# A change to a kernel

A Trainium2 kernel in Tile for eight cores. Each change is traced through the code before it is run; then its result is given, and at the end why.

## The reference

~~~python
import numpy as np
import jax
import jax.numpy as jnp
def _softmax(x, axis=-1):
    return jax.nn.softmax(x, axis=axis)
def _gelu(x):
    return jax.nn.gelu(x, approximate=True)
def _silu(x):
    return jax.nn.silu(x)
def _sigmoid(x):
    return jax.nn.sigmoid(x)
def _layernorm(x, axis=-1, eps=1e-5):
    m = jnp.mean(x, axis=axis, keepdims=True)
    v = jnp.var(x, axis=axis, keepdims=True)
    return (x - m) / jnp.sqrt(v + eps)
def _scatter_add(tgt, idx, src, axis=0):
    return tgt.at[idx].add(src)
def _segment_sum(src, seg, n):
    return jax.ops.segment_sum(src, seg, n)
kernel_name = 'mk_adj_resnorm_d1_adj_1024_4cbaf3'
def setup_float32(seed: int = 0):
    np.random.seed(seed)
    _w = jnp.asarray
    def _rec_inputs():
        import jax
        import jax.numpy as jnp
        _gk = jax.random.key(0)
        x = -0.0002928 + 1 * jax.random.normal(jax.random.fold_in(_gk, 1), (4096, 1024), jnp.float32)
        _w = (1.0 + jnp.arange(4096, dtype=jnp.float32)) ** -0.5
        _w = _w / _w.mean()
        _pij = jnp.clip(0.0078125 * _w[:, None] * _w[None, :], 0.0, 1.0)
        _a = jax.random.uniform(jax.random.fold_in(_gk, 2), (4096, 4096)) < _pij
        _af = _a.astype(jnp.float32)
        adj = _af
        return x, adj
    x, adj = _rec_inputs()
    def _L0_gnn_setup():
        import jax, jax.numpy as jnp
        import numpy as np
        N = 4096
        D_IN = 1024
        H = 16
        DH = D_IN // H
        ALPHA = 0.2
        MASK_VAL = -65500.0
        key = jax.random.key(0)
        ks = jax.random.split(key, 7)
        x = jax.random.normal(ks[0], (N, D_IN), dtype=jnp.float32)
        adj = jax.random.randint(ks[1], (N, N), 0, 2).astype(jnp.float32)
        s = 1.0 / np.sqrt(D_IN)
        W_seq = jax.random.normal(ks[2], (D_IN, D_IN), dtype=jnp.float32) * s
        a1 = jax.random.normal(ks[3], (DH,), dtype=jnp.float32) / np.sqrt(DH)
        a2 = jax.random.normal(ks[4], (DH,), dtype=jnp.float32) / np.sqrt(DH)
        W_out = jax.random.normal(ks[5], (D_IN, D_IN), dtype=jnp.float32) * s
        b_out = jax.random.normal(ks[6], (D_IN,), dtype=jnp.float32) * 0.01
        return {'x': x, 'adj': adj, 'W_seq': W_seq, 'a1': a1, 'a2': a2, 'W_out': W_out, 'b_out': b_out}
    _L0_gnn_all = _L0_gnn_setup()
    _L0_gnn_in = {k: v for k, v in _L0_gnn_all.items() if k in ('W_seq', 'a1', 'a2', 'W_out', 'b_out', )}
    del _L0_gnn_all
    return {
        "x": x,
        "adj": adj,
        "L0_gnn_W_seq": _L0_gnn_in["W_seq"],
        "L0_gnn_a1": _L0_gnn_in["a1"],
        "L0_gnn_a2": _L0_gnn_in["a2"],
        "L0_gnn_W_out": _L0_gnn_in["W_out"],
        "L0_gnn_b_out": _L0_gnn_in["b_out"],
    }
def reference_float32(x, adj, L0_gnn_W_seq, L0_gnn_a1, L0_gnn_a2, L0_gnn_W_out, L0_gnn_b_out):
    import jax
    import jax.numpy as jnp
    def _L0_gnn_ref(x, adj, W_seq, a1, a2, W_out, b_out):
        import jax, jax.numpy as jnp
        import numpy as np
        N = 4096
        D_IN = 1024
        H = 16
        DH = D_IN // H
        ALPHA = 0.2
        MASK_VAL = -65500.0
        seq = (x @ W_seq).reshape(N, H, DH)
        score1 = jnp.einsum('nhd,d->hn', seq, a1)
        score2 = jnp.einsum('nhd,d->hn', seq, a2)
        scores = score1[:, :, None] + score2[:, None, :]
        scores = jax.nn.leaky_relu(scores, negative_slope=ALPHA)
        scores = scores + (1.0 - adj)[None, :, :] * MASK_VAL
        attn = jax.nn.softmax(scores, axis=-1)
        hidden = jnp.einsum('hij,jhd->ihd', attn, seq).reshape(N, D_IN)
        hidden = hidden @ W_out + b_out
        return jax.nn.elu(hidden)
    x = _layernorm(x + _L0_gnn_ref(x, adj, L0_gnn_W_seq, L0_gnn_a1, L0_gnn_a2, L0_gnn_W_out, L0_gnn_b_out), axis=-1)
    return x
_drawn_inputs = setup_float32
def setup_float32(seed=0):
    import zlib
    import numpy as np
    out = dict(_drawn_inputs(seed))
    spreads = {}
    factors = {'L0_gnn_b_out': 6.155}
    for name, (base, spread) in spreads.items():
        noise = np.random.default_rng([zlib.crc32(name.encode()), seed]).standard_normal(out[name].shape)
        drawn = base * np.exp(spread * noise) if base else spread * noise
        out[name] = jnp.asarray(drawn.astype(out[name].dtype))
    for name, factor in factors.items():
        out[name] = (out[name] * factor).astype(out[name].dtype)
    return out
def setup_inputs():
    return {k: jnp.asarray(v).astype(jnp.bfloat16) for k, v in setup_float32(0).items()}
def reference(**inputs):
    out = reference_float32(**{k: v.astype(jnp.float32) for k, v in inputs.items()})
    return jax.tree.map(lambda v: v.astype(jnp.bfloat16), out)
~~~

## The kernel

This version passes the check below.

~~~python
from contextlib import ExitStack
from concourse import bass, mybir
from concourse import replica_groups as RG
from concourse.libnrt import PhysicalAddress, get_dma_mask_from_physical
from concourse.masks import make_identity
A = mybir.ActivationFunctionType
O = mybir.AluOpType
AX = mybir.AxisListType
BF = mybir.dt.bfloat16
F32 = mybir.dt.float32
P = 128
H = 16
DH = 64
E1 = 65
NG = 4
HG = H // NG
VW = HG * E1
GW = 4 * (VW + HG) + 2 * (VW + HG)
def input_shard_spec():
    return {"adj": (("core_a", "core_b", "hbm"), None)}
def kernel(tc, ins, outs):
    nc = tc.nc
    x, adj = ins["x"], ins["adj"]
    wseq, wout = ins["L0_gnn_W_seq"], ins["L0_gnn_W_out"]
    a1, a2, bout = ins["L0_gnn_a1"], ins["L0_gnn_a2"], ins["L0_gnn_b_out"]
    out = outs[0]
    groups = [list(range(8))]
    es = ExitStack()
    with es:
        keep = es.enter_context(tc.sbuf_pool(name="keep", bufs=1))
        ident = keep.tile([P, P], BF, name="ident")
        make_identity(nc, ident[:])
        xs = keep.tile([P, 4, 1024], BF, name="xs")
        bo = keep.tile([1, 1024], BF, name="bo")
        ones = keep.tile([1, P], BF, name="ones")
        R16 = keep.tile([P, 4, H], BF, name="R16")
        s1k = keep.tile([P, 4, H], F32, name="s1k")
        hidT = keep.tile([P, 8, 512], BF, name="hidT")
        adjD = keep.tile([P, 4, 5, 512], BF, name="adjD")
        adjX = keep.tile([P, 4, 3, 512], BF, name="adjX")
        An = keep.tile([P, 4, 4, 3, P], BF, name="An")
        Vs = [keep.tile([P, 8, GW], BF, name=f"V{g}") for g in range(NG)]
        rpool = es.enter_context(tc.sbuf_pool(name="rpool", bufs=3))
        psR = es.enter_context(tc.psum_pool(name="psR", bufs=1))
        nc.vector.memset(ones[:], 1.0)
        def vviews(g):
            full = Vs[g][:]
            V = full[:, :, 0:4 * VW].rearrange("p r (t h e) -> p r t h e", t=4, e=E1)
            o = 4 * VW
            C = full[:, :, o:o + 4 * HG].rearrange("p r (t h) -> p r t h", t=4)
            o += 4 * HG
            nC = full[:, :, o:o + 2 * HG].rearrange("p r (t h) -> p r t h", t=2)
            o += 2 * HG
            Vp = full[:, :, o:o + 2 * VW].rearrange("p r (t h e) -> p r t h e", t=2, e=E1)
            return V, C, nC, Vp
        def make_R(h):
            pr = psR.tile([P, 512], F32, name="pr")
            for t in range(4):
                nc.tensor.matmul(pr[:, t * P:(t + 1) * P], R16[:, t, h:h + 1].broadcast_to([P, P]), ident[:], start=True, stop=True)
            rb = rpool.tile([P, 512], BF, name="rb")
            nc.scalar.copy(rb[:], pr[:])
            return rb
        with (
            tc.sbuf_pool(name="pre", bufs=1) as pre,
            tc.sbuf_pool(name="prew", bufs=2) as prew,
            tc.psum_pool(name="psT", bufs=3) as psT,
            tc.psum_pool(name="psS", bufs=3) as psS,
        ):
            av = pre.tile([P, 2, DH], BF, name="av")
            xT = pre.tile([P, 8, 512], BF, name="xT")
            wv = wseq.rearrange("(k p) c -> p k c", p=P)
            pid = nc.sync.partition_id()
            Wg = []
            for g in range(NG):
                w_t = prew.tile([P, 8, 256], BF, name="w_t")
                nc.scalar.dma_start(out=w_t[:], in_=wv[:, :, g * 256:(g + 1) * 256])
                Wg.append(w_t)
                if g == 0:
                    nc.scalar.dma_start(out=av[:, 0, :], in_=a1[None, :].broadcast_to([P, DH]))
                    nc.scalar.dma_start(out=av[:, 1, :], in_=a2[None, :].broadcast_to([P, DH]))
            for t in range(4):
                nc.sync.dma_start(out=xs[:, t, :], in_=x[bass.ds(pid * 512 + t * P, P), :])
            adv = adj.rearrange("(t p) (q c) -> p t q c", p=P, q=4)
            stg = []
            for q in range(4):
                st = prew.tile([P, 4, 5, P], BF, name="stg")
                nc.sync.dma_start(out=An[:, :, q, 0:2, :].rearrange("p t j c -> p t (j c)"), in_=adv[:, :, q, 0:256])
                nc.sync.dma_start(out=st[:, :, 0:2, :].rearrange("p t j c -> p t (j c)"), in_=adv[:, :, q, 256:512])
                nc.sync.dma_start(out=An[:, :, q, 2, :], in_=adv[:, :, q, 512:640])
                nc.sync.dma_start(out=st[:, :, 2:5, :].rearrange("p t j c -> p t (j c)"), in_=adv[:, :, q, 640:1024])
                stg.append(st)
            nc.sync.dma_start(out=bo[:], in_=bout[None, :])
            for t in range(4):
                pt = psT.tile([P, 8, P], BF, name="pt")
                for k in range(8):
                    nc.tensor.transpose(pt[:, k, :], xs[:, t, k * P:(k + 1) * P], ident[:])
                if t % 2:
                    nc.scalar.copy(xT[:, :, t * P:(t + 1) * P], pt[:])
                else:
                    nc.vector.tensor_copy(xT[:, :, t * P:(t + 1) * P], pt[:])
            incs = []
            with tc.collective(replica_groups=groups, shared_outs=[v[:] for v in Vs], sems=NG) as cc:
                for g in range(NG):
                    mine = pre.tile([P, GW], BF, name=f"mine{g}")
                    Vm = mine[:, 0:4 * VW].rearrange("p (t h e) -> p t h e", t=4, e=E1)
                    o = 4 * VW
                    Cm = mine[:, o:o + 4 * HG].rearrange("p (t h) -> p t h", t=4)
                    o += 4 * HG
                    nCm = mine[:, o:o + 2 * HG].rearrange("p (t h) -> p t h", t=2)
                    o += 2 * HG
                    Vp = mine[:, o:o + 2 * VW].rearrange("p (t h e) -> p t h e", t=2, e=E1)
                    pss = []
                    for th in range(2):
                        ps = psS.tile([P, 2, HG, DH], F32, name="ps")
                        pss.append(ps)
                        for t2 in range(2):
                            t = th * 2 + t2
                            for k in range(8):
                                nc.tensor.matmul(
                                    ps[:, t2].rearrange("p h e -> p (h e)"), xT[:, k, t * P:(t + 1) * P],
                                    Wg[g][:, k, :], start=(k == 0), stop=(k == 7))
                    for w in (1, 0):
                        for th in range(2):
                            ps = pss[th]
                            tsl = slice(th * 2, th * 2 + 2)
                            psf = ps[:].rearrange("p t h e -> p (t h) e")
                            tmp = prew.tile([P, 2 * HG, DH], F32, name="tmp")
                            nc.vector.tensor_tensor(tmp[:], psf, av[:, w:w + 1, :].broadcast_to([P, 2 * HG, DH]), op=O.mult)
                            if w == 0:
                                s1v = s1k[:, tsl, g * HG:(g + 1) * HG]
                                nc.vector.tensor_reduce(out=s1v, in_=tmp[:].rearrange("p (t h) e -> p t h e", t=2), op=O.add, axis=AX.X)
                                nc.scalar.activation(R16[:, tsl, g * HG:(g + 1) * HG], s1v, A.Exp, scale=0.8)
                                continue
                            s2 = prew.tile([P, 2, HG], F32, name="s2")
                            Bf = prew.tile([P, 2, HG], F32, name="Bf")
                            nc.vector.tensor_reduce(out=s2[:].rearrange("p t h -> p (t h)"), in_=tmp[:], op=O.add, axis=AX.X)
                            nc.scalar.activation(Bf[:], s2[:], A.Exp)
                            nc.scalar.activation(Cm[:, tsl, :], s2[:], A.Exp, scale=-0.8)
                            nc.scalar.copy(Vm[:, tsl, :, DH], Bf[:])
                            for t2 in range(2):
                                nc.vector.tensor_tensor(
                                    Vm[:, th * 2 + t2, :, 0:DH], ps[:, t2],
                                    Bf[:, t2, :, None].broadcast_to([P, HG, DH]), op=O.mult)
                            if th == 0:
                                nc.gpsimd.tensor_scalar(nCm, Cm[:, 0:2, :], -1.0, None, op0=O.mult)
                                for t2 in range(2):
                                    nc.gpsimd.tensor_tensor(Vp[:, t2], Vm[:, t2], Cm[:, t2, :, None].broadcast_to([P, HG, E1]), op=O.mult)
                    incs.append(cc.remote_dma_broadcast_einops(Vs[g][:], mine[:], remote_sem=cc.sems[g], repeat="R p f -> S p R f"))
                for g in range(NG):
                    cc.wait_inc(cc.sems[g], incs[g], acquire=[Vs[g][:]])
            rbs = {}
            for q in range(4):
                for dst, src, n, eng in ((adjD[:, q, 0:2], stg[q][:, :, 0:2, :], 2, 0), (adjD[:, q, 2:4], stg[q][:, :, 2:4, :], 2, 0),
                                         (adjD[:, q, 4:5], stg[q][:, :, 4:5, :], 1, 0), (adjX[:, q, 0:2], An[:, :, q, 0:2, :], 2, 0),
                                         (adjX[:, q, 2:3], An[:, :, q, 2:3, :], 1, 0)):
                    pt = psT.tile([P, 2, 4, P], BF, name="pt")
                    for jj in range(n):
                        for t in range(4):
                            nc.tensor.transpose(pt[:, jj, t, :], src[:, t, jj, :], ident[:])
                    nc.scalar.copy(dst.rearrange("p a (t i) -> p a t i", t=4), pt[:, 0:n])
            for h in range(3):
                rbs[h] = make_R(h)
        with (
            tc.sbuf_pool(name="work", bufs=4, reuse_waits="tile") as work,
            tc.sbuf_pool(name="xw", bufs=6, reuse_waits="tile") as xw,
            tc.psum_pool(name="psA", bufs=2, reuse_waits="tile") as psA,
            tc.psum_pool(name="psX", bufs=3, reuse_waits="tile") as psX,
            tc.psum_pool(name="psH", bufs=2, reuse_waits="tile") as psH,
        ):
            for h in range(H):
                g, hh = divmod(h, HG)
                V, C, nC, Vp = vviews(g)
                rb = rbs[h] if h in rbs else make_R(h)
                dg = work.tile([P, 4, P], BF, name="dg")
                nc.vector.tensor_tensor(dg[:], rb[:].rearrange("p (t i) -> p t i", t=4), ident[:, None, :].broadcast_to([P, 4, P]), op=O.mult)
                acc = psA.tile([P, 4, E1], F32, name="acc")
                state = {"n": 0}
                total = 44 * 4
                def mm(stat, mov):
                    for ib in range(4):
                        n = state["n"]
                        state["n"] += 1
                        nc.tensor.matmul(acc[:, ib, :], stat[:, ib * P:(ib + 1) * P], mov, start=(n == 0), stop=(n == total - 1))
                late = []
                for q in range(4):
                    xt = []
                    for xi, (r, t) in enumerate(((2 * q, 0), (2 * q, 1), (2 * q + 1, 0))):
                        rm = psX.tile([P, 512], F32, name="rm")
                        for ib in range(4):
                            nc.tensor.matmul(rm[:, ib * P:(ib + 1) * P], An[:, ib, q, xi, :], dg[:, ib, :], start=True, stop=True)
                        Tx = xw.tile([P, 512], BF, name="Tx")
                        nc.scalar.activation(Tx[:], rm[:], A.Relu, bias=nC[:, r, t, hh:hh + 1])
                        xt.append((Tx, r, t, xi))
                    T = work.tile([P, 5, 512], BF, name="T")
                    dj = ((2 * q + 1, 2), (2 * q + 1, 3), (2 * q, 2), (2 * q, 3), (2 * q + 1, 1))
                    slots = (3, 4, 0, 1, 2)
                    for (r, t), s in zip(dj, slots):
                        nc.vector.tensor_scalar(T[:, s, :], rb[:], C[:, r, t, hh:hh + 1], None, op0=O.max)
                        if s == 4:
                            nc.gpsimd.tensor_tensor(T[:, 3:5], T[:, 3:5], adjD[:, q, 3:5], op=O.mult)
                    nc.vector.tensor_tensor(T[:, 0:3], T[:, 0:3], adjD[:, q, 0:3], op=O.mult)
                    for Tx, r, t, xi in xt:
                        mm(adjX[:, q, xi, :], Vp[:, r, t, hh, :])
                    for r, t, s in ((2 * q, 2, 0), (2 * q, 3, 1), (2 * q + 1, 1, 2)):
                        mm(T[:, s, :], V[:, r, t, hh, :])
                    for Tx, r, t, xi in xt:
                        mm(Tx[:], V[:, r, t, hh, :])
                    for a in late:
                        mm(*a)
                    late = [(T[:, s, :], V[:, 2 * q + 1, t, hh, :]) for t, s in ((2, 3), (3, 4))]
                for a in late:
                    mm(*a)
                rec = work.tile([P, 4], F32, name="rec")
                nc.vector.reciprocal(rec[:], acc[:, :, DH])
                if h % 2 == 0:
                    hid = work.tile([P, 4, 2, DH], BF, name="hid")
                for ib in range(4):
                    nc.scalar.activation(hid[:, ib, h % 2, :], acc[:, ib, 0:DH], A.Copy, scale=rec[:, ib:ib + 1])
                if h % 2 == 1:
                    ph = psH.tile([P, 4, P], BF, name="ph")
                    for ib in range(4):
                        nc.tensor.transpose(ph[:, ib, :], hid[:, ib].rearrange("p a e -> p (a e)"), ident[:])
                    nc.scalar.copy(hidT[:, h // 2, :], ph[:].rearrange("p t i -> p (t i)"))
        with (
            tc.sbuf_pool(name="tail", bufs=2) as tail,
            tc.psum_pool(name="psO", bufs=2) as psO,
        ):
            wo = Vs[0][:].rearrange("p r f -> p (r f)")[:, 0:8192].rearrange("p (k c) -> p k c", k=8)
            nc.sync.dma_start(out=wo, in_=wout.rearrange("(k p) c -> p k c", p=P))
            ob = adjX[:].rearrange("p q j i -> p (q j i)")[:, 0:4096].rearrange("p (t c) -> p t c", t=4)
            Gs = [Vs[g][:].rearrange("p r f -> p (r f)")[:, 0:8192].rearrange("p (r c) -> p r c", r=8) for g in (1, 2, 3)]
            Gs.append(adjD[:].rearrange("p q j i -> p (q j i)")[:, 0:8192].rearrange("p (r c) -> p r c", r=8))
            mh = tail.tile([P, 1], F32, name="mh")
            nc.gpsimd.memset(mh[:], -0.5)
            for ib in range(4):
                po = psO.tile([P, 2, 512], F32, name="po")
                for c in range(2):
                    nc.tensor.matmul(po[:, c, :], ones[:], bo[:, c * 512:(c + 1) * 512], start=True, stop=False)
                    for k in range(8):
                        nc.tensor.matmul(po[:, c, :], hidT[:, k, ib * P:(ib + 1) * P], wo[:, k, c * 512:(c + 1) * 512], start=False, stop=(k == 7))
                pof = po[:].rearrange("p a b -> p (a b)")
                ex = tail.tile([P, 1024], BF, name="ex")
                z = tail.tile([P, 1024], F32, name="z")
                st = tail.tile([P, 2, 6], F32, name="st")
                mv_ = tail.tile([P, 2], F32, name="mv_")
                sd = tail.tile([P, 1], F32, name="sd")
                rs = tail.tile([P, 1], F32, name="rs")
                nm = tail.tile([P, 1], F32, name="nm")
                nc.scalar.activation(ex[:], pof, A.Exp)
                nc.vector.scalar_tensor_tensor(z[:], pof, 0.0, xs[:, ib, :], op0=O.max, op1=O.add)
                nc.vector.scalar_tensor_tensor(z[:], ex[:], 1.0, z[:], op0=O.min, op1=O.add)
                for c in range(2):
                    nc.vector.bn_stats(out=st[:, c, :], in_=z[:, c * 512:(c + 1) * 512])
                nc.vector.bn_aggr(out=mv_[:], in_=st[:])
                nc.vector.tensor_scalar(sd[:], mv_[:, 1:2], 1e-5, None, op0=O.add)
                nc.gpsimd.tensor_tensor(rs[:], sd[:], mh[:], op=O.pow)
                nc.vector.scalar_tensor_tensor(nm[:], mv_[:, 0:1], -1.0, rs[:], op0=O.mult, op1=O.mult)
                nc.scalar.activation(ob[:, ib, :], z[:], A.Identity, scale=rs[:], bias=nm[:])
            ov = out.rearrange("(r t p) c -> p r t c", p=P, t=4)
            with tc.collective(replica_groups=groups, shared_outs=Gs, sems=4) as cc:
                for arm in tc.SwitchCoreId([mybir.EngineType.Pool], n=128):
                    rank = arm.logical % 8
                    base = arm.logical - rank
                    tgt = RG.logical_to_physical_core_id(base, arm.node_id_4)
                    pa = PhysicalAddress.from_phys(tgt, node_id=arm.node_id_4)
                    if rank == 0:
                        cc.wait_entry_barrier(synchronizes=Gs)
                        tot = 0
                        for r in range(1, 8):
                            src = RG.logical_to_physical_core_id(base + r, arm.node_id_4)
                            tot += get_dma_mask_from_physical(src, tgt).bit_count()
                        for ib in range(4):
                            cc.wait_inc(cc.sems[ib], tot, acquire=[Gs[ib]])
                    else:
                        mask = get_dma_mask_from_physical(arm.pa.phys, tgt)
                        for ib in range(4):
                            cc.remote_dma(Gs[ib][:, rank, :], ob[:, ib, :], remote_sem=cc.sems[ib], pid=pa.pnc, routing_id=pa.rid, dma_engine_mask=mask)
            n = 0
            for ib in range(4):
                for r in range(8):
                    src = ob[:, ib, :] if r == 0 else Gs[ib][:, r, :]
                    (nc.sync if n % 2 == 0 else nc.scalar).dma_start(out=ov[:, r, ib, :], in_=src)
                    n += 1
~~~

## The check

Each version is built for the chip and then run in the instruction-level simulator with its race detector on. The run must end, and the outputs must be finite and agree with the reference within bounds. A version can fail by a data race, a semaphore race, a deadlock, NaN or inf, wrong values, a read of memory that it has not written, or a refusal by the build. The simulator fills memory that was never written with NaN and refuses most reads of bytes that still belong to an earlier tile. Tile gives a tile its slot at its first write; tiles of one tag take their slots in the order in which the code first writes them, while other ready work may be reordered; a deadlock over slots is found when the kernel is built.

## Change 1, to the kernel above

~~~diff
--- before.py
+++ after.py
@@ -35,6 +35,7 @@
         ones = keep.tile([1, P], BF, name="ones")
         R16 = keep.tile([P, 4, H], BF, name="R16")
         s1k = keep.tile([P, 4, H], F32, name="s1k")
+        Wa = keep.tile([P, 8, 32], BF, name="Wa")
         hidT = keep.tile([P, 8, 512], BF, name="hidT")
         adjD = keep.tile([P, 4, 5, 512], BF, name="adjD")
         adjX = keep.tile([P, 4, 3, 512], BF, name="adjX")
@@ -62,104 +63,122 @@
             return rb
         with (
             tc.sbuf_pool(name="pre", bufs=1) as pre,
-            tc.sbuf_pool(name="prew", bufs=2) as prew,
+            tc.sbuf_pool(name="prem", bufs=1) as prem,
             tc.psum_pool(name="psT", bufs=3) as psT,
             tc.psum_pool(name="psS", bufs=3) as psS,
+            tc.psum_pool(name="psW", bufs=1) as psW,
         ):
-            av = pre.tile([P, 2, DH], BF, name="av")
-            xT = pre.tile([P, 8, 512], BF, name="xT")
+            stg = [pre.tile([P, 4, 5, P], BF, name=f"stg{q}") for q in range(2)]
+            W = pre.tile([P, NG, 8, 256], BF, name="W")
+            abd = pre.tile([P, 2, 2], BF, name="abd")
+            Bf = pre.tile([P, 4, H], F32, name="Bf")
+            xT = hidT
+            WT = adjD[:].rearrange("p q j i -> p (q j i)")[:, 0:8192].rearrange("p (c k) -> p c k", c=8)
             wv = wseq.rearrange("(k p) c -> p k c", p=P)
             pid = nc.sync.partition_id()
-            Wg = []
             for g in range(NG):
-                w_t = prew.tile([P, 8, 256], BF, name="w_t")
-                nc.scalar.dma_start(out=w_t[:], in_=wv[:, :, g * 256:(g + 1) * 256])
-                Wg.append(w_t)
-                if g == 0:
-                    nc.scalar.dma_start(out=av[:, 0, :], in_=a1[None, :].broadcast_to([P, DH]))
-                    nc.scalar.dma_start(out=av[:, 1, :], in_=a2[None, :].broadcast_to([P, DH]))
+                nc.scalar.dma_start(out=W[:, g], in_=wv[:, :, g * 256:(g + 1) * 256])
+            nc.vector.memset(abd[:], 0.0)
+            for w, aw in ((0, a1), (1, a2)):
+                for hh in range(2):
+                    nc.gpsimd.dma_start(out=abd[hh * DH:(hh + 1) * DH, hh, w:w + 1], in_=aw[:, None])
             for t in range(4):
                 nc.sync.dma_start(out=xs[:, t, :], in_=x[bass.ds(pid * 512 + t * P, P), :])
             adv = adj.rearrange("(t p) (q c) -> p t q c", p=P, q=4)
-            stg = []
-            for q in range(4):
-                st = prew.tile([P, 4, 5, P], BF, name="stg")
+            def load_adj(q):
+                st = stg[q % 2]
                 nc.sync.dma_start(out=An[:, :, q, 0:2, :].rearrange("p t j c -> p t (j c)"), in_=adv[:, :, q, 0:256])
                 nc.sync.dma_start(out=st[:, :, 0:2, :].rearrange("p t j c -> p t (j c)"), in_=adv[:, :, q, 256:512])
                 nc.sync.dma_start(out=An[:, :, q, 2, :], in_=adv[:, :, q, 512:640])
                 nc.sync.dma_start(out=st[:, :, 2:5, :].rearrange("p t j c -> p t (j c)"), in_=adv[:, :, q, 640:1024])
-                stg.append(st)
+            load_adj(0)
+            load_adj(1)
             nc.sync.dma_start(out=bo[:], in_=bout[None, :])
+            flip = [0]
+            def pcopy(dst, src):
+                flip[0] ^= 1
+                if flip[0]:
+                    nc.scalar.copy(dst, src)
+                else:
+                    nc.vector.tensor_copy(dst, src)
+            psw = psW.tile([P, 8, 8, 4], F32, name="psw")
+            for g in range(NG):
+                for c2 in range(2):
+                    pt = psT.tile([P, 8, P], BF, name="pt")
+                    for k in range(8):
+                        nc.tensor.transpose(pt[:, k, :], W[:, g, k, c2 * P:(c2 + 1) * P], ident[:])
+                    c = g * 2 + c2
+                    pcopy(WT[:, c, :].rearrange("p (k j) -> p k j", k=8), pt[:])
+                    for k in range(8):
+                        nc.tensor.matmul(psw[:, k, c, :], WT[:, c, k * P:(k + 1) * P], abd[:].rearrange("p a b -> p (a b)"), start=True, stop=True)
+            nc.vector.tensor_copy(Wa[:], psw[:].rearrange("p k c j -> p k (c j)"))
             for t in range(4):
                 pt = psT.tile([P, 8, P], BF, name="pt")
                 for k in range(8):
                     nc.tensor.transpose(pt[:, k, :], xs[:, t, k * P:(k + 1) * P], ident[:])
-                if t % 2:
-                    nc.scalar.copy(xT[:, :, t * P:(t + 1) * P], pt[:])
-                else:
-                    nc.vector.tensor_copy(xT[:, :, t * P:(t + 1) * P], pt[:])
+                pcopy(xT[:, :, t * P:(t + 1) * P], pt[:])
+            pssc = psS.tile([P, 4, H, 2], F32, name="ps")
+            for t in range(4):
+                for k in range(8):
+                    nc.tensor.matmul(pssc[:, t].rearrange("p h w -> p (h w)"), xT[:, k, t * P:(t + 1) * P], Wa[:, k, :], start=(k == 0), stop=(k == 7))
+            s1v = pssc[:, :, :, 0]
+            s2v = pssc[:, :, :, 1]
+            nc.scalar.activation(Bf[:], s2v, A.Exp)
+            mines = []
+            for g in range(NG):
+                mine = prem.tile([P, GW], BF, name=f"mine{g}")
+                Vm = mine[:, 0:4 * VW].rearrange("p (t h e) -> p t h e", t=4, e=E1)
+                o = 4 * VW
+                Cm = mine[:, o:o + 4 * HG].rearrange("p (t h) -> p t h", t=4)
+                o += 4 * HG
+                nCm = mine[:, o:o + 2 * HG].rearrange("p (t h) -> p t h", t=2)
+                o += 2 * HG
+                Vp = mine[:, o:o + 2 * VW].rearrange("p (t h e) -> p t h e", t=2, e=E1)
+                hs = slice(g * HG, (g + 1) * HG)
+                nc.scalar.activation(Cm, s2v[:, :, hs], A.Exp, scale=-0.8)
+                nc.scalar.copy(Vm[:, :, :, DH], Bf[:, :, hs])
+                nc.gpsimd.tensor_scalar(nCm, Cm[:, 0:2, :], -1.0, None, op0=O.mult)
+                mines.append((mine, Vm, Cm, Vp, hs))
+            nc.scalar.activation(R16[:], s1v, A.Exp, scale=0.8)
+            nc.scalar.copy(s1k[:], s1v)
+            def adjT(q):
+                st = stg[q % 2]
+                for dst, src, n in ((adjD[:, q, 0:2], st[:, :, 0:2, :], 2), (adjD[:, q, 2:4], st[:, :, 2:4, :], 2),
+                                    (adjD[:, q, 4:5], st[:, :, 4:5, :], 1), (adjX[:, q, 0:2], An[:, :, q, 0:2, :], 2),
+                                    (adjX[:, q, 2:3], An[:, :, q, 2:3, :], 1)):
+                    pt = psT.tile([P, 2, 4, P], BF, name="pt")
+                    for jj in range(n):
+                        for t in range(4):
+                            nc.tensor.transpose(pt[:, jj, t, :], src[:, t, jj, :], ident[:])
+                    pcopy(dst.rearrange("p a (t i) -> p a t i", t=4), pt[:, 0:n])
+            rbs = {}
             incs = []
             with tc.collective(replica_groups=groups, shared_outs=[v[:] for v in Vs], sems=NG) as cc:
                 for g in range(NG):
-                    mine = pre.tile([P, GW], BF, name=f"mine{g}")
-                    Vm = mine[:, 0:4 * VW].rearrange("p (t h e) -> p t h e", t=4, e=E1)
-                    o = 4 * VW
-                    Cm = mine[:, o:o + 4 * HG].rearrange("p (t h) -> p t h", t=4)
-                    o += 4 * HG
-                    nCm = mine[:, o:o + 2 * HG].rearrange("p (t h) -> p t h", t=2)
-                    o += 2 * HG
-                    Vp = mine[:, o:o + 2 * VW].rearrange("p (t h e) -> p t h e", t=2, e=E1)
-                    pss = []
+                    mine, Vm, Cm, Vp, hs = mines[g]
                     for th in range(2):
                         ps = psS.tile([P, 2, HG, DH], F32, name="ps")
-                        pss.append(ps)
                         for t2 in range(2):
                             t = th * 2 + t2
                             for k in range(8):
                                 nc.tensor.matmul(
                                     ps[:, t2].rearrange("p h e -> p (h e)"), xT[:, k, t * P:(t + 1) * P],
-                                    Wg[g][:, k, :], start=(k == 0), stop=(k == 7))
-                    for w in (1, 0):
-                        for th in range(2):
-                            ps = pss[th]
-                            tsl = slice(th * 2, th * 2 + 2)
-                            psf = ps[:].rearrange("p t h e -> p (t h) e")
-                            tmp = prew.tile([P, 2 * HG, DH], F32, name="tmp")
-                            nc.vector.tensor_tensor(tmp[:], psf, av[:, w:w + 1, :].broadcast_to([P, 2 * HG, DH]), op=O.mult)
-                            if w == 0:
-                                s1v = s1k[:, tsl, g * HG:(g + 1) * HG]
-                                nc.vector.tensor_reduce(out=s1v, in_=tmp[:].rearrange("p (t h) e -> p t h e", t=2), op=O.add, axis=AX.X)
-                                nc.scalar.activation(R16[:, tsl, g * HG:(g + 1) * HG], s1v, A.Exp, scale=0.8)
-                                continue
-                            s2 = prew.tile([P, 2, HG], F32, name="s2")
-                            Bf = prew.tile([P, 2, HG], F32, name="Bf")
-                            nc.vector.tensor_reduce(out=s2[:].rearrange("p t h -> p (t h)"), in_=tmp[:], op=O.add, axis=AX.X)
-                            nc.scalar.activation(Bf[:], s2[:], A.Exp)
-                            nc.scalar.activation(Cm[:, tsl, :], s2[:], A.Exp, scale=-0.8)
-                            nc.scalar.copy(Vm[:, tsl, :, DH], Bf[:])
+                                    W[:, g, k, :], start=(k == 0), stop=(k == 7))
+                        tsl = slice(th * 2, th * 2 + 2)
+                        nc.vector.tensor_tensor(
+                            Vm[:, tsl, :, 0:DH], ps[:], Bf[:, tsl, hs, None].broadcast_to([P, 2, HG, DH]), op=O.mult)
+                        if th == 0:
                             for t2 in range(2):
-                                nc.vector.tensor_tensor(
-                                    Vm[:, th * 2 + t2, :, 0:DH], ps[:, t2],
-                                    Bf[:, t2, :, None].broadcast_to([P, HG, DH]), op=O.mult)
-                            if th == 0:
-                                nc.gpsimd.tensor_scalar(nCm, Cm[:, 0:2, :], -1.0, None, op0=O.mult)
-                                for t2 in range(2):
-                                    nc.gpsimd.tensor_tensor(Vp[:, t2], Vm[:, t2], Cm[:, t2, :, None].broadcast_to([P, HG, E1]), op=O.mult)
+                                nc.gpsimd.tensor_tensor(Vp[:, t2], Vm[:, t2], Cm[:, t2, :, None].broadcast_to([P, HG, E1]), op=O.mult)
                     incs.append(cc.remote_dma_broadcast_einops(Vs[g][:], mine[:], remote_sem=cc.sems[g], repeat="R p f -> S p R f"))
+                    adjT(g)
+                    if g < 2:
+                        load_adj(g + 2)
+                    if g == 0:
+                        rbs[0] = make_R(0)
+                        rbs[1] = make_R(1)
                 for g in range(NG):
                     cc.wait_inc(cc.sems[g], incs[g], acquire=[Vs[g][:]])
-            rbs = {}
-            for q in range(4):
-                for dst, src, n, eng in ((adjD[:, q, 0:2], stg[q][:, :, 0:2, :], 2, 0), (adjD[:, q, 2:4], stg[q][:, :, 2:4, :], 2, 0),
-                                         (adjD[:, q, 4:5], stg[q][:, :, 4:5, :], 1, 0), (adjX[:, q, 0:2], An[:, :, q, 0:2, :], 2, 0),
-                                         (adjX[:, q, 2:3], An[:, :, q, 2:3, :], 1, 0)):
-                    pt = psT.tile([P, 2, 4, P], BF, name="pt")
-                    for jj in range(n):
-                        for t in range(4):
-                            nc.tensor.transpose(pt[:, jj, t, :], src[:, t, jj, :], ident[:])
-                    nc.scalar.copy(dst.rearrange("p a (t i) -> p a t i", t=4), pt[:, 0:n])
-            for h in range(3):
-                rbs[h] = make_R(h)
         with (
             tc.sbuf_pool(name="work", bufs=4, reuse_waits="tile") as work,
             tc.sbuf_pool(name="xw", bufs=6, reuse_waits="tile") as xw,
~~~

### Trace

1. The hunks in order.
   - `Wa` [P,8,32] BF is added to `keep`.
   - `prew` is dropped, and `prem` (bufs=1) and `psW` (1 bank) are added.
   - `av`, the old `xT` and `w_t` go. `stg0/1`, `W`, `abd` and `Bf` come in `pre`. `xT` now aliases `hidT`, and `WT` aliases elements 0..8191 of `adjD`.
   - `load_adj(q)` replaces the four-trip load.
   - `pcopy` alternates ScalarE and VectorE.
   - A block computes `Wa = W_seq·a` through `psw`; scores come from `pssc`, under tag `ps`.
   - The `mine` tiles are all allocated before the collective.
   - `adjT`, two late loads and `make_R(0/1)` move into the collective. `rb` 2 is left to the head loop.

2. PSUM. `psR` takes 1, `psT` 3, `psS` 3 and `psW` 1, which is 8 of 8 banks. `psw` is 8·8·4·4 = 1024 B, `pssc` is 4·16·2·4 = 512 B, `ps` is 2·4·64·4 = 2048 B and both `pt` shapes are 2048 B. Each fits one bank, and in the later scope 1+2+3+2 = 8 is unchanged.

3. SBUF in bytes. `keep`: 256+8192+2048+256+128+256+512+8192+20480+12288+12288 = 64896, and `Vs` adds 4·25344 = 101376, giving 166272. `rpool` adds 3072: 169344. `pre`: 2·5120 + 16384 + 32 + 256 = 26912. `prem`: 4·3168 = 12672. The total is 208928, against about 208 KiB. It fits with about 3,900 B left. In the head loop, 169344 + 4·7200 + 6144 = 204288 also fits.

4. Could the four `mine` tiles share one slot and deadlock, all being live at once? They are named `mine{g}`. `Vs` are named `V{g}` in `keep` with bufs=1 and are also all live together, so the name separates the slots. The same holds for `stg{q}`.

5. `abd`. The `memset` covers all of it, then four DMAs write `abd[hh*DH:(hh+1)*DH, hh, w:w+1]` from `aw[:, None]`, both sides [64,1]. For hh=1 partitions 64..127 get a column at hh=1, and zeros stay elsewhere. SWDGE may write any SBUF partition, with no cast. Memset before DMA is a write after write on one tile, so it gets a wait.

6. The weight product. g=0, c2=0: eight transposes give `pt[col, k, row]`, and `WT[:, 0, k*128+j]` holds W[k·128+j, col]. The matmul with stationary `WT[:, c, k*P:(k+1)*P]` and moving [P,4] gives `psw[j,k,c,:]` = sums for (hh,w). Middle, g=2, c2=1: c=5, heads 10 and 11. Last: c=7, heads 14 and 15. The flat index is c·4+hh·2+w = 2·(2c+hh)+w, which is what `"p h w -> p (h w)"` expects. The layout agrees.

7. Every `psw` matmul has `start=True` in one bank. Does a later one spoil an earlier one? The Trainium skill's PSUM page says that `first_mm` clears bits, not data, and here no group accumulates over several matmuls. The columns are disjoint. The single reader, `tensor_copy(Wa...)`, comes after all of them through the tile dependence.

8. `pssc`. For t=0, k=0..7 accumulate with start at 0; then t=1, up to t=3. The groups run one after another, so a later start meets only finished columns. Stationary `xT[:,k,...]` has row k·128+p, as does `Wa[:,k,:]`.

9. Precision. `Wa` is rounded to BF. Its entries are near 1/32 and the dot product has 1024 terms, so the score error is near 32·(1/32)·2^-9, about 0.002 or less. `R16` and `Cm` already carry BF rounding of that order, and the softmax averages it. Small against any reasonable bound.

10. Does the `WT` alias race with `adjT`? `adjT(0)` writes `adjD[:,0,...]`, elements 0..2559, which are `WT` c=0..2. The readers are the `psw` matmuls, earlier in the trace on the same tile, and Tile derives the write-after-read wait. `hidT` as `xT`: its last reader is the g=3 matmuls, its first new write is `hidT[:, 0, :]` at h=1, and the same tracking orders them.

11. Reuse of `stg`. Order: `load_adj(0)`, `load_adj(1)`; in the collective `adjT(0)`, `load_adj(2)` into stg0, `adjT(1)`, `load_adj(3)` into stg1, `adjT(2)`, `adjT(3)`. Each refill follows its readers, and each `adjT(q)` reads what load q wrote. `An[:, :, q]` is filled in the same load. No q is skipped.

12. Could these SP loads close a cycle? `load_adj(2)` waits for PE transposes that need only load 0 and a `pt` slot. Those slots are freed by ACT or DVE copies, which wait on PE alone. The remote sends wait for `mine`, and nothing in `mine` waits on stg. No loop appears.

13. Slots of `ps`. First `pssc`, then g=0 th 0 and 1; g=1 th 0 needs one of their slots, for example that of `pssc`. Its readers are ACT ops (`Bf`, `Cm` four times, `R16`, `s1k`), all traced before and independent of the later `ps`. All eight `ps` have one DVE reader each.

14. The merged `tensor_tensor` into `Vm[:, tsl, :, 0:DH]` has free dims 2, 4, 64, where formerly there were two. The DVE page on operands gives this form three 3-D patterns, and the SBUF page puts the partition outside the step/count pairs. `Bf[:, tsl, hs, None]` has steps 16, 1, 0, so it fits. Only one input lies in PSUM, and the output is in SBUF.

15. The contents of `mine`. V columns 0..63 come from the DVE, column 64 from the ACT copy of `Bf`, `Cm` for all four t, `nCm` from `Cm[:,0:2]`, and `Vp` for t=0,1 from `Vm[:, t2]` with 65 columns. The sum is 1040+16+8+520 = 1584 = GW. All of it is written before the broadcast.

16. Engines. GpSimd reads only `mine` here, never PSUM. `pcopy` on DVE reads BF PSUM, which is allowed at element alignment, and writes SBUF. The transposes into `pt` have even, unit-step runs.

17. The semaphores of the collective are unchanged: four broadcasts, `incs[g]` and four waits with acquire. `Vs` is touched locally only after them. `mine` now lies in `prem`, bytes 196256..208927, and later `work`/`xw` tiles overlap it. The send is the last reader of `mine`, and a tile release depends on all accessors. The code of the remote send is not printed beyond the call.

18. `make_R(0)` and `make_R(1)` read `R16`, written before the collective by one activation over all heads. `rb` takes slots 0 and 1, h=2 slot 2, and h=3 reuses slot 0 after the readers of h=0. `pr` has one slot and is emptied each time.

19. Weighing. No step leads to a fault. The riskiest new accesses are `WT` over `adjD` and `xT` over `hidT`, closed because both are views of the same tracked `keep` tiles. What remains is a builder check on the [64,1] DMA or on local loads within the collective, which no printed line shows as refused. The forecast is a pass.

Verdict before the run: it passes the check (chance of passing: 83 in 100).

### Result

The version passed the check.

## Why change 1 passed

A near version gave wrong values:

~~~text
AssertionError: relative error 1.855526e-01 > 2e-2
assert 0.1855526314096197 < 0.02
~~~

From that version to this one:

~~~diff
--- before.py
+++ after.py
@@ -86,5 +86,5 @@
                 nc.sync.dma_start(out=xs[:, t, :], in_=x[bass.ds(pid * 512 + t * P, P), :])
             adv = adj.rearrange("(t p) (q c) -> p t q c", p=P, q=4)
-            for q in range(4):
+            def load_adj(q):
                 st = stg[q % 2]
                 nc.sync.dma_start(out=An[:, :, q, 0:2, :].rearrange("p t j c -> p t (j c)"), in_=adv[:, :, q, 0:256])
@@ -92,6 +92,7 @@
                 nc.sync.dma_start(out=An[:, :, q, 2, :], in_=adv[:, :, q, 512:640])
                 nc.sync.dma_start(out=st[:, :, 2:5, :].rearrange("p t j c -> p t (j c)"), in_=adv[:, :, q, 640:1024])
-                if q == 1:
-                    nc.sync.dma_start(out=bo[:], in_=bout[None, :])
+            load_adj(0)
+            load_adj(1)
+            nc.sync.dma_start(out=bo[:], in_=bout[None, :])
             flip = [0]
             def pcopy(dst, src):
@@ -172,4 +173,6 @@
                     incs.append(cc.remote_dma_broadcast_einops(Vs[g][:], mine[:], remote_sem=cc.sems[g], repeat="R p f -> S p R f"))
                     adjT(g)
+                    if g < 2:
+                        load_adj(g + 2)
                     if g == 0:
                         rbs[0] = make_R(0)
~~~

The easiest break is the reuse of `stg`. The starting kernel called `prew.tile` for each of its four q, so each load wrote its own tile, and a slot of two had to be released by its readers first. Here `stg` is two fixed `pre` tiles picked by `st = stg[q % 2]`. Tile orders conflicting accesses to one tile as the code traces them, so only code order decides which adjacency chunk `adjT(q)` sees.

The lines that keep it right are `adjT(g)` followed by `if g < 2:` and `load_adj(g + 2)`. Load 2 enters stg0 after the transposes of q=0 have read it, and load 3 enters stg1 after those of q=1. `adjT(2)` and `adjT(3)` come later still.

The near version issued all four loads in `for q in range(4):`, before any `adjT`. Loads 2 and 3 then replaced the contents of both tiles, correctly ordered, so no race was reported. By the code, `adjT(0)` transposed q=2's data and `adjT(1)` q=3's. `adjD[:, 0]` and `adjD[:, 1]` held the wrong masks, while `An`, indexed by q, and so `adjX`, stayed right. The message gives finite values with relative error 0.1855 against 0.02. It does not name `stg`, but the two versions differ in these loads alone, apart from where `bo` is loaded in the text.

On a chip. No chip run of this version is shown, and a pass in the simulator leaves that open.

The trace in hindsight. The forecast was right. Step 11 decided it: it lists loads and transposes in traced order, "Each refill follows its readers, and each `adjT(q)` reads what load q wrote", which is exactly what the near version breaks. Its closing step instead named `WT` over `adjD` and `xT` over `hidT` as riskiest, and left `stg` out of that ranking.

The sums recount: 166272, 208928 with about 3,900 B left, 204288, and 1584 for `GW`. The pass settles, for the build and simulator, the doubts of step 19: the [64,1] DMA into `abd` and local loads inside the collective. It also shows that the rounding estimated in step 9 stays within the bound. Step 17 rested partly on the unprinted body of the remote send.

To carry over. When a change replaces per-iteration pool tiles by a fixed list picked with `q % 2`, write out loads and reads in traced order and check that each refill comes after the last read of the previous contents: dependency tracking orders a too-early refill cleanly and yields wrong values, not a race.
